# Reordered start-up schedule: preparation jobs, first-round softmax and layer-norm work across PE, ScalarE and VectorE

A Trainium2 kernel in raw Bass, reviewed for correctness before it was run.

## The reference

~~~python
import numpy as np
import jax
import jax.numpy as jnp
def _softmax(x, axis=-1):
    return jax.nn.softmax(x, axis=axis)
def _gelu(x):
    return jax.nn.gelu(x, approximate=True)
def _silu(x):
    return jax.nn.silu(x)
def _sigmoid(x):
    return jax.nn.sigmoid(x)
def _layernorm(x, axis=-1, eps=1e-05):
    m = jnp.mean(x, axis=axis, keepdims=True)
    v = jnp.var(x, axis=axis, keepdims=True)
    return (x - m) / jnp.sqrt(v + eps)
def _scatter_add(tgt, idx, src, axis=0):
    return tgt.at[idx].add(src)
def _segment_sum(src, seg, n):
    return jax.ops.segment_sum(src, seg, n)
kernel_name = 'mk_flamingo_gated_d1_seqx_r8_bda07d'
def setup_inputs(seed: int=0):
    np.random.seed(seed)
    _w = jnp.asarray
    def _rec_inputs():
        import jax
        import jax.numpy as jnp
        _rk = jax.random.key(seed)
        x = -9.806e-05 + 1 * jax.random.normal(jax.random.fold_in(_rk, 1), (16, 128, 128), jnp.float32)
        _lenS = 128 - jax.random.randint(jax.random.fold_in(_rk, 7), (16,), 0, max(1, 128 // 4) + 1, jnp.int32)
        _lenS2 = 77 - jax.random.randint(jax.random.fold_in(_rk, 8), (16,), 0, max(1, 77 // 4) + 1, jnp.int32)
        _ctx_1024P = jax.random.normal(jax.random.fold_in(_rk, 11), (16, 16, 128), jnp.float32)
        _ctx_1024c = jax.random.dirichlet(jax.random.fold_in(_rk, 511), 0.3 * jnp.ones((16,), jnp.float32), (16, 77))
        _ctx_1024t = jnp.einsum('bsk,bkd->bsd', _ctx_1024c, _ctx_1024P)
        _ctx_1024t = _ctx_1024t * jax.lax.rsqrt(jnp.mean(jnp.square(_ctx_1024t)) + 1e-12) * 0.953939
        ctx_1024 = -1.52775e-05 + 0.999936 * (_ctx_1024t + 0.3 * jax.random.normal(jax.random.fold_in(_rk, 611), (16, 77, 128), jnp.float32))
        _g = jax.random.normal(jax.random.fold_in(_rk, 9001), (2, 1), jnp.float32)
        _g = jnp.sign(_g) * jnp.maximum(jnp.abs(_g), 1.0) + (_g == 0) * 1.0
        g_xattn = _g[0]
        g_ffn = _g[1]
        return (x, ctx_1024, g_xattn, g_ffn)
    x, ctx_1024, g_xattn, g_ffn = _rec_inputs()
    def _L0_xattn_setup():
        import jax, jax.numpy as jnp
        import numpy as np
        D = 128
        NUM_ITERS = 3
        EPS = 1e-06
        SCALE = D ** (-0.5)
        def rmsnorm(x, w, eps=EPS):
            return x * jax.lax.rsqrt(jnp.mean(x * x, axis=-1, keepdims=True) + eps) * w
        def gru_cell(x, h, wih, whh, bih, bhh):
            gx = x @ wih.T + bih
            gh = h @ whh.T + bhh
            xr, xz, xn = jnp.split(gx, 3, axis=-1)
            hr, hz, hn = jnp.split(gh, 3, axis=-1)
            r = jax.nn.sigmoid(xr + hr)
            z = jax.nn.sigmoid(xz + hz)
            n = jnp.tanh(xn + r * hn)
            return (1.0 - z) * n + z * h
        key = jax.random.key(seed)
        ks = jax.random.split(key, 8)
        B, K, M, d = (8, 64, 512, D)
        w_std = d ** (-0.5)
        return {'slots': jax.random.normal(ks[0], (B, K, d), jnp.float32), 'P': jax.random.normal(ks[1], (B, M, d), jnp.float32), 'Wq': jax.random.normal(ks[2], (d, d), jnp.float32) * w_std, 'Wk': jax.random.normal(ks[3], (d, d), jnp.float32) * w_std, 'Wv': jax.random.normal(ks[4], (d, d), jnp.float32) * w_std, 'gru_wih': jax.random.normal(ks[5], (3 * d, d), jnp.float32) * w_std, 'gru_whh': jax.random.normal(ks[6], (3 * d, d), jnp.float32) * w_std, 'gru_bih': jnp.zeros((3 * d,), jnp.float32), 'gru_bhh': jnp.zeros((3 * d,), jnp.float32), 'slot_norm_w': jnp.ones((d,), jnp.float32), 'input_norm_w': jnp.ones((d,), jnp.float32)}
    _L0_xattn_all = _L0_xattn_setup()
    _L0_xattn_in = {k: v for k, v in _L0_xattn_all.items() if k in ('Wq', 'Wk', 'Wv', 'gru_wih', 'gru_whh', 'gru_bih', 'gru_bhh', 'slot_norm_w', 'input_norm_w')}
    del _L0_xattn_all
    def _L0_ffn_setup():
        import math
        import jax, jax.numpy as jnp
        import numpy as np
        B, T, H = (4, 256, 128)
        E, K, F = (8, 2, 256)
        CAP_FACTOR = 1.25
        def _moe_forward(x, Wg, W_in, W_out):
            b, t, h = x.shape
            xf = x.reshape(-1, h)
            S = xf.shape[0]
            C = int(math.ceil(K * S / E * CAP_FACTOR))
            logits = xf @ Wg
            probs = jax.nn.softmax(logits, axis=-1)
            top_vals, top_idx = jax.lax.top_k(probs, K)
            flat_idx = top_idx.T.reshape(-1)
            onehot = jax.nn.one_hot(flat_idx, E, dtype=jnp.int32)
            cum = jnp.cumsum(onehot, axis=0) - 1
            loc = jnp.take_along_axis(cum, flat_idx[:, None], axis=1)[:, 0]
            loc = loc.reshape(K, S).T
            keep = loc < C
            gates = top_vals * keep.astype(top_vals.dtype)
            denom = jnp.maximum(gates.sum(-1, keepdims=True), 1e-09)
            gates = gates / denom
            loc_c = jnp.where(keep, loc, C)
            e_flat = top_idx.reshape(-1)
            l_flat = loc_c.reshape(-1)
            xk = jnp.broadcast_to(xf[:, None, :], (S, K, h)).reshape(-1, h)
            xk = jnp.where(keep.reshape(-1, 1), xk, 0.0)
            buf = jnp.zeros((E, C + 1, h), x.dtype).at[e_flat, l_flat].set(xk)
            inp = buf[:, :C]
            hid = jnp.einsum('ech,ehf->ecf', inp, W_in)
            a, g = jnp.split(hid, 2, axis=-1)
            hid = jax.nn.gelu(a, approximate=False) * g
            out_e = jnp.einsum('ecf,efh->ech', hid, W_out)
            out_pad = jnp.concatenate([out_e, jnp.zeros((E, 1, h), out_e.dtype)], axis=1)
            gathered = out_pad[e_flat, l_flat].reshape(S, K, h)
            y = (gathered * gates[..., None]).sum(axis=1)
            return y.reshape(b, t, h)
        key = jax.random.key(seed)
        k1, k2, k3, k4 = jax.random.split(key, 4)
        x = jax.random.normal(k1, (B, T, H), dtype=jnp.float32)
        Wg = jax.random.normal(k2, (H, E), dtype=jnp.float32) * 0.02
        W_in = jax.random.normal(k3, (E, H, 2 * F), dtype=jnp.float32) * (1.0 / math.sqrt(H))
        W_out = jax.random.normal(k4, (E, F, H), dtype=jnp.float32) * (1.0 / math.sqrt(F))
        return {'x': x, 'Wg': Wg, 'W_in': W_in, 'W_out': W_out}
    _L0_ffn_all = _L0_ffn_setup()
    _L0_ffn_in = {k: v for k, v in _L0_ffn_all.items() if k in ('Wg', 'W_in', 'W_out')}
    del _L0_ffn_all
    return {'x': x, 'ctx_1024': ctx_1024, 'g_xattn': g_xattn, 'g_ffn': g_ffn, 'L0_xattn_Wq': _L0_xattn_in['Wq'], 'L0_xattn_Wk': _L0_xattn_in['Wk'], 'L0_xattn_Wv': _L0_xattn_in['Wv'], 'L0_xattn_gru_wih': _L0_xattn_in['gru_wih'], 'L0_xattn_gru_whh': _L0_xattn_in['gru_whh'], 'L0_xattn_gru_bih': _L0_xattn_in['gru_bih'], 'L0_xattn_gru_bhh': _L0_xattn_in['gru_bhh'], 'L0_xattn_slot_norm_w': _L0_xattn_in['slot_norm_w'], 'L0_xattn_input_norm_w': _L0_xattn_in['input_norm_w'], 'L0_ffn_Wg': _L0_ffn_in['Wg'], 'L0_ffn_W_in': _L0_ffn_in['W_in'], 'L0_ffn_W_out': _L0_ffn_in['W_out']}
def reference(x, ctx_1024, g_xattn, g_ffn, L0_xattn_Wq, L0_xattn_Wk, L0_xattn_Wv, L0_xattn_gru_wih, L0_xattn_gru_whh, L0_xattn_gru_bih, L0_xattn_gru_bhh, L0_xattn_slot_norm_w, L0_xattn_input_norm_w, L0_ffn_Wg, L0_ffn_W_in, L0_ffn_W_out):
    import jax
    import jax.numpy as jnp
    def _L0_xattn_ref(slots, P, Wq, Wk, Wv, gru_wih, gru_whh, gru_bih, gru_bhh, slot_norm_w, input_norm_w):
        import jax, jax.numpy as jnp
        import numpy as np
        D = 128
        NUM_ITERS = 3
        EPS = 1e-06
        SCALE = D ** (-0.5)
        def rmsnorm(x, w, eps=EPS):
            return x * jax.lax.rsqrt(jnp.mean(x * x, axis=-1, keepdims=True) + eps) * w
        def gru_cell(x, h, wih, whh, bih, bhh):
            gx = x @ wih.T + bih
            gh = h @ whh.T + bhh
            xr, xz, xn = jnp.split(gx, 3, axis=-1)
            hr, hz, hn = jnp.split(gh, 3, axis=-1)
            r = jax.nn.sigmoid(xr + hr)
            z = jax.nn.sigmoid(xz + hz)
            n = jnp.tanh(xn + r * hn)
            return (1.0 - z) * n + z * h
        Pn = rmsnorm(P, input_norm_w)
        k_proj = Pn @ Wk.T
        v_proj = Pn @ Wv.T
        for _ in range(NUM_ITERS):
            sn = rmsnorm(slots, slot_norm_w)
            q_proj = sn @ Wq.T
            scores = jnp.einsum('bkd,bmd->bkm', q_proj, k_proj) * SCALE
            attn = jax.nn.softmax(scores, axis=-2)
            attn = attn / (jnp.sum(attn, axis=-1, keepdims=True) + EPS)
            updates = jnp.einsum('bkm,bmd->bkd', attn, v_proj)
            slots = gru_cell(updates, slots, gru_wih, gru_whh, gru_bih, gru_bhh)
        return slots
    def _L0_ffn_ref(x, Wg, W_in, W_out):
        import math
        import jax, jax.numpy as jnp
        import numpy as np
        B, T, H = (4, 256, 128)
        E, K, F = (8, 2, 256)
        CAP_FACTOR = 1.25
        def _moe_forward(x, Wg, W_in, W_out):
            b, t, h = x.shape
            xf = x.reshape(-1, h)
            S = xf.shape[0]
            C = int(math.ceil(K * S / E * CAP_FACTOR))
            logits = xf @ Wg
            probs = jax.nn.softmax(logits, axis=-1)
            top_vals, top_idx = jax.lax.top_k(probs, K)
            flat_idx = top_idx.T.reshape(-1)
            onehot = jax.nn.one_hot(flat_idx, E, dtype=jnp.int32)
            cum = jnp.cumsum(onehot, axis=0) - 1
            loc = jnp.take_along_axis(cum, flat_idx[:, None], axis=1)[:, 0]
            loc = loc.reshape(K, S).T
            keep = loc < C
            gates = top_vals * keep.astype(top_vals.dtype)
            denom = jnp.maximum(gates.sum(-1, keepdims=True), 1e-09)
            gates = gates / denom
            loc_c = jnp.where(keep, loc, C)
            e_flat = top_idx.reshape(-1)
            l_flat = loc_c.reshape(-1)
            xk = jnp.broadcast_to(xf[:, None, :], (S, K, h)).reshape(-1, h)
            xk = jnp.where(keep.reshape(-1, 1), xk, 0.0)
            buf = jnp.zeros((E, C + 1, h), x.dtype).at[e_flat, l_flat].set(xk)
            inp = buf[:, :C]
            hid = jnp.einsum('ech,ehf->ecf', inp, W_in)
            a, g = jnp.split(hid, 2, axis=-1)
            hid = jax.nn.gelu(a, approximate=False) * g
            out_e = jnp.einsum('ecf,efh->ech', hid, W_out)
            out_pad = jnp.concatenate([out_e, jnp.zeros((E, 1, h), out_e.dtype)], axis=1)
            gathered = out_pad[e_flat, l_flat].reshape(S, K, h)
            y = (gathered * gates[..., None]).sum(axis=1)
            return y.reshape(b, t, h)
        return _moe_forward(x, Wg, W_in, W_out)
    x = x + jnp.tanh(g_xattn[0]) * _L0_xattn_ref(_layernorm(x, axis=-1), ctx_1024, L0_xattn_Wq, L0_xattn_Wk, L0_xattn_Wv, L0_xattn_gru_wih, L0_xattn_gru_whh, L0_xattn_gru_bih, L0_xattn_gru_bhh, L0_xattn_slot_norm_w, L0_xattn_input_norm_w)
    x = x + jnp.tanh(g_ffn[0]) * _L0_ffn_ref(_layernorm(x, axis=-1), L0_ffn_Wg, L0_ffn_W_in, L0_ffn_W_out)
    return x
_drawn_inputs = setup_inputs
def setup_inputs(seed=0):
    import zlib
    import numpy as np
    out = dict(_drawn_inputs(seed))
    spreads = {'L0_xattn_gru_bih': (0.0, 0.1),
     'L0_xattn_gru_bhh': (0.0, 0.1),
     'L0_xattn_slot_norm_w': (1.0, 0.2),
     'L0_xattn_input_norm_w': (1.0, 0.2)}
    factors = {}
    for name, (base, spread) in spreads.items():
        noise = np.random.default_rng([zlib.crc32(name.encode()), seed]).standard_normal(out[name].shape)
        drawn = base * np.exp(spread * noise) if base else spread * noise
        out[name] = jnp.asarray(drawn.astype(out[name].dtype))
    for name, factor in factors.items():
        out[name] = (out[name] * factor).astype(out[name].dtype)
    return out
~~~

## The kernel before

This version passed the check below.

Parts that the change does not touch are left out, as marked.

~~~python
from contextlib import ExitStack
import concourse.bass as bass
from concourse import mybir
F32 = mybir.dt.float32
F32R = mybir.dt.float32r
BF16 = mybir.dt.bfloat16
I32 = mybir.dt.int32
ALU = mybir.AluOpType
ACT = mybir.ActivationFunctionType
AX = mybir.AxisListType
P = 128
D = 128
K = 128
NUM_ITERS = 3
LN_EPS = 1e-5
RMS_EPS = 1e-6
ATTN_EPS = 1e-6
SCALE = D ** -0.5
GB = 4
GN = GB * K
TOPK = 2
def flamingo_block(nc, x, ctx_in, g_xattn, g_ffn, Wq, Wk, Wv, wih, whh, bih, bhh, slot_w, input_w, Wg, W_in, W_out,
                   out):
    B, _, _ = x.shape
    M = ctx_in.shape[1]
    E = Wg.shape[1]
    F = W_out.shape[1]
    G = B // GB
    NS = G * NUM_ITERS
    CAP = -(-TOPK * B * K * 5 // (4 * E))
    CH = CAP // P
    WIN = 2 * CAP
    PAY = 8
    ROW = D + PAY
    TOK1, PR, RK, EX1 = D, D + 1, D + 3, D + 5
    T = B * K
    FC = F // P
    NA = 3
    HALF = [(0, NA), (NA, CH)]
    NCT = [6, 5, 5]
    CT0 = [0, 6, 11]
    FAR = 1.0e5
    assert CAP % P == 0 and K == P and D == P and sum(NCT) == B
    with ExitStack() as st:
        def sb(name, shape, dt=F32):
            return st.enter_context(nc.sbuf_tensor(name, shape, dt))
        def sem(name):
            return st.enter_context(nc.semaphore(name))
        shares = nc.dram_tensor("shares", [TOPK * T, D], F32, kind="Internal").ap()
        late = nc.dram_tensor("late", [T, D], F32, kind="Internal").ap()
        windows = nc.dram_tensor("windows", [E * WIN, ROW], F32, kind="Internal").ap()
# ... lines 52 to 81 left out
        ctxT = sb("ctxT", [P, B, M])
        score_w = sb("score_w", [P, B, M + E])
        v_one = sb("v_one", [M, B, D + 1])
        csq = sb("csq", [M, B, D])
# ... lines 86 to 133 left out
        ex = sb("ex", [P, GB, E])
        pz = sb("pz", [P, GB])
        pinv = sb("pinv", [P, GB])
        nmr = sb("nmr", [P, B])
        prod = sb("prod", [P, GB, TOPK, E])
        brow = sb("brow", [P, GB, TOPK])
        far = sb("far", [P, GB, TOPK])
        dest_f = sb("dest_f", [P, GB, TOPK])
        dest = sb("dest", [P, B, TOPK], I32)
        cnt = sb("cnt", [P, E])
        start_f = sb("start_f", [P, E])
        start = sb("start", [P, E], I32)
        win = sb("win", [P, 2, CH, ROW])
        winT_hi, winT_lo = sb("winT_hi", [P, 2, CAP], F32R), sb("winT_lo", [P, 2, CAP], F32R)
        w_in_hi, w_in_lo = sb("w_in_hi", [P, 2, 2 * F], F32R), sb("w_in_lo", [P, 2, 2 * F], F32R)
        act_a = sb("act_a", [P, 2, NA * P])
        hid = sb("hid", [P, 2, FC, CAP])
        y = sb("y", [P, 2, CH, D])
        m_eq = sb("m_eq", [P, CH, E])
        m_t = sb("m_t", [P, CH])
        m_i = sb("m_i", [P, CH])
        m_d = sb("m_d", [P, CH])
        m_p = sb("m_p", [P, CH, TOPK])
        m_n = sb("m_n", [P, CH])
        m_a = sb("m_a", [P, CH])
        m_b = sb("m_b", [P, CH])
        m_g = sb("m_g", [P, 2, CH])
        m_z = sb("m_z", [P, CH])
        idx = sb("idx", [P, 2, CH], I32)
        bank = [st.enter_context(nc.psum_tensor(f"bank{i}", [P, 512], F32)) for i in range(8)]
        score_ps, turn_ps = bank[0], bank[1]
        hr_ps, hz_ps, hn_ps, xn_ps = bank[4:8]
        def rank_ps(g):
            return bank[3 if g else 0][:, 0:GB * TOPK * E]
        def state_of(g):
            return slotsT[:, g * GB:(g + 1) * GB, :].rearrange("p b k -> p (b k)")
        def upd_ps(j):
            return bank[2 + j // 2][:, (j % 2) * 256:(j % 2) * 256 + D + 1]
        names = ("ld_rows ld_wqk ld_wv ld_whh ld_wih ld_wg ld_g consts ident_ok pre_mm pre_act pre_dve cols_ok "
                 "csq_ok csum_ok cms_ok rstdc_ok st0_ok mv0_ok ve0_ok rs0_ok sq0_ok sqe_ok rstd_ready slots0_ok "
                 "hcols_ok biases_ok tg_ok vones_ok "
                 "upd_done upd_out updT_done updT_out state_turned stats_sum sms_ready scores_done scores_out "
                 "scoresT_done nmaxraw_ok nmax_ready exp_done zinv_ok probs_ready asum_ok ainv_ok hn_done hn_out "
                 "r_gate z_gate n_gate r_done z_done rhn_ok narg_ready cand_ready diff_ok gdiff_ok state_ready "
                 "x1_ready st1_ok mv1_ok ve1_ok rs1_ok rows_ready lg_done logit_ok centre_ok wgc_ok std0_ok xw_ok nmr_ok ft earg_ok ex_ok "
                 "oh_ok before_ok rank_out rank_done dest_ok cnt_done start_ok zeroed prefilled scattered "
                 "win_read0 win_read1 winT_done winT_ok unit_done gelu_done hid_done outA_done outB_done "
                 "moe idx_ok gate_ok y_ready shared0 shared1 late_sent sum_ok out_ready stored ld_win0 ld_win1 ld_wout0 ld_wout1 gate_step w_hi_ok upd_lo_ok hi_ok split_ok w_in_hi_ok w_in_ok winT_hi_ok").split()
        S = {n: sem(n) for n in names}
        ld_late = [sem(f"ld_late{g}") for g in range(G)]
        ld_share = [sem(f"ld_share{g}") for g in range(G)]
        ld_ctx = [sem(f"ld_ctx{c}") for c in range(3)]
        ld_x = [sem(f"ld_x{g}") for g in range(G)]
        block = st.enter_context(nc.Block())
        jobs = [("ctxT", 0, 1, "act"), ("params", 0, 0, "dve"), ("slots0T", 0, 4, "act"), ("score_w", 0, 5, "dve"),
                ("ctxT", 1, 2, "act"), ("ctxT", 2, 3, "act"), ("router", 0, 6, "dve"), ("v", 0, 7, "dve"),
                ("slots0T", 1, 4, "act"), ("whhT", 0, 5, "dve"), ("wihT", 0, 6, "dve"), ("v", 1, 2, "dve"),
                ("score_w", 1, 3, "dve"), ("slots0T", 2, 4, "act"), ("v", 2, 7, "dve"), ("score_w", 2, 5, "dve"),
                ("v", 3, 6, "dve"), ("slots0T", 3, 4, "act")]
        FIRST = 7
        SECOND = 13
        def taken(i):
            return S["pre_" + jobs[i][3]], sum(j[3] == jobs[i][3] for j in jobs[:i + 1])
        def job(what, part):
            return [j[:2] for j in jobs].index((what, part))
        UNITS = 2 * FC
        LINKS = 9
        def later(e, first=2):
            return not isinstance(e, int) or e >= first
        def load_shares(eng, g):
            for k, dst in enumerate((slots0, x_tok)):
                r0 = k * T + g * GN
                eng.dma_start(dst[:, g * GB:(g + 1) * GB, :], shares[r0:r0 + GN, :].rearrange("(b p) d -> p b d", p=P))\
                    .then_inc(ld_share[g], 16)
        def load_late(eng, g):
            eng.dma_start(late_in[:, g * GB:(g + 1) * GB, :], late[g * GN:(g + 1) * GN, :]
                          .rearrange("(b p) d -> p b d", p=P)).then_inc(ld_late[g], 16)
        def store_out(eng, g):
            eng.wait_ge(S["out_ready"], g + 1)
            eng.dma_start(out[g * GB:(g + 1) * GB].rearrange("b p d -> p b d"),
                          x1[:, g * GB:(g + 1) * GB, :]).then_inc(S["stored"], 16)
        @block.sync
        def _(sp):
            def load_ctx(c):
                c0, n = CT0[c], NCT[c]
                sp.dma_start(ctx_tok[:, c0:c0 + n, :], ctx_in[c0:c0 + n].rearrange("b m d -> m b d"))\
                    .then_inc(ld_ctx[c], 16)
            load_ctx(0)
            sp.dma_start(wk_sb[:], Wk).then_inc(S["ld_wqk"], 16)
            sp.dma_start(wq_sb[:], Wq).then_inc(S["ld_wqk"], 16)
            for i, v in enumerate((slot_w, input_w)):
                sp.dma_start(prow[6 + i:7 + i, :], v.rearrange("(a p) -> a p", a=1)).then_inc(S["ld_rows"], 16)
            sp.dma_start(wv_sb[:], Wv).then_inc(S["ld_wv"], 16)
            sp.dma_start(wg_sb[:], Wg).then_inc(S["ld_wg"], 16)
            load_ctx(1)
            load_ctx(2)
            sp.dma_start(whh_sb[:], whh.rearrange("(c p) d -> p c d", p=P)).then_inc(S["ld_whh"], 16)
            sp.dma_start(wih_sb[:], wih.rearrange("(c p) d -> p c d", p=P)).then_inc(S["ld_wih"], 16)
            for i, v in enumerate((g_xattn, g_ffn)):
                sp.dma_start(gts[:, i:i + 1], v.rearrange("(a b) -> a b", a=1).to_broadcast([P, 1]))\
                    .then_inc(S["ld_g"], 16)
            for e in range(2):
                sp.dma_start(win_w[:, e, :], W_in[e]).then_inc(S[f"ld_win{e}"], 16)
                sp.dma_start(wout_w[:, e], W_out[e].rearrange("(c p) h -> p c h", p=P)).then_inc(S[f"ld_wout{e}"], 16)
            sp.wait_ge(S["consts"], 4)
            for e in range(E):
                dst = windows[e * WIN + CAP:(e + 1) * WIN, :].rearrange("(p c) r -> p (c r)", c=CH)
                sp.dma_start(dst, zeros[:]).then_inc(S["zeroed"], 16)
            for g in range(G):
                for dst in (shares[g * GN:(g + 1) * GN], shares[T + g * GN:T + (g + 1) * GN],
                            late[g * GN:(g + 1) * GN]):
                    sp.dma_start(dst.rearrange("(p c) d -> p (c d)", c=GB), zeros[:, 0:GN])\
                        .then_inc(S["prefilled"], 16)
            sp.wait_ge(S["start_ok"], 1)
# ... lines 248 to 282 left out
        def _(pool):
# ... lines 284 to 323 left out
            def split_first(g):
                pool.wait_ge(*taken(job("slots0T", g)))
                split_state(g, g)
            rstd_x(0)
# ... lines 328 to 386 left out
        def _(act):
# ... lines 388 to 397 left out
            def context_squares(g):
# ... lines 399 to 402 left out
                last.then_inc(S["csum_ok"], 1)
            def take(i):
                what, part, bk, who = jobs[i]
                act.wait_ge(S["pre_mm"], i + 1)
                if what == "ctxT":
                    b0, n = CT0[part], NCT[part]
                    src, dst = bank[bk][:, 0:n * M], ctxT[:, b0:b0 + n, :].rearrange("p b m -> p (b m)")
                elif what == "slots0T":
                    src = bank[bk][:]
                    dst = slotsT[:, part * GB:(part + 1) * GB, :].rearrange("p b k -> p (b k)")
                else:
                    src, hi = bank[bk][:, 0:3 * D], {"whhT": whh_hi, "wihT": wih_hi}[what]
                    nc.scalar.activation(hi[:].rearrange("p c d -> p (c d)"), src, ACT.Copy)\
                        .then_inc(S["w_hi_ok"], 1)
# ... lines 417 to 419 left out
            for i in (0, 2, 4, 5):
                take(i)
            context_squares(1)
            for i in (8, 9):
                take(i)
            def exps(s, g):
                par = g % 2
                act.wait_ge(S["nmax_ready"], s + 1)
                if not isinstance(s, int) or s >= 2:
                    act.wait_ge(S["upd_done"], s - 1)
                for j in range(GB):
                    b = g * GB + j
                    last = nc.scalar.activation(probs[:, par, j, :], turn_ps[0:M, j * K:(j + 1) * K], ACT.Exp,
                                                bias=nmax[:, j:j + 1], scale=rstd_c[:, b:b + 1],
                                                accum_out=zsum[:, j:j + 1])
                last.then_inc(S["exp_done"], 1)
            def stats(s):
                act.wait_ge(S["state_turned"], s - 1)
                act.wait_ge(S["sms_ready"], s - 2)
                for j in range(GB):
                    last = nc.scalar.activation(sjunk[:, j, :], turn_ps[:, j * D:(j + 1) * D], ACT.Square,
                                                accum_out=ssum[:, j:j + 1])
                last.then_inc(S["stats_sum"], 1)
            def candidate(s):
                act.wait_ge(S["narg_ready"], s + 1)
                if not isinstance(s, int) or s >= 1:
                    act.wait_ge(S["state_ready"], s)
                nc.scalar.activation(cand[:], narg[:], ACT.Tanh, bias=cols[:, 2:3]).then_inc(S["cand_ready"], 1)
            def step(s, g, with_stats=True, with_next=True):
                if with_stats:
                    stats(s)
                if not isinstance(s, int) or s >= 1:
                    candidate(s - 1)
                act.wait_ge(S["updT_done"], s + 1)
                if not isinstance(s, int) or s >= 1:
                    act.wait_ge(S["n_gate"], s)
                nc.scalar.activation(upd_hi[:], bank[2][:], ACT.Copy).then_inc(S["updT_out"], 1)
                if with_next:
                    exps(s + 1, (g + 1) % G)
                act.wait_ge(S["hn_done"], s + 1)
                if not isinstance(s, int) or s >= 1:
                    act.wait_ge(S["rhn_ok"], s)
                nc.scalar.activation(hnb[:], hn_ps[:], ACT.Identity, bias=hcols[:, 5:6], scale=0.5)\
                    .then_inc(S["hn_out"], 1)
                act.wait_ge(S["r_gate"], s + 1)
                nc.scalar.activation(tr[:], hr_ps[:], ACT.Tanh, bias=rzb[:, 0:1], scale=0.5).then_inc(S["r_done"], 1)
                act.wait_ge(S["z_gate"], s + 1)
                if not isinstance(s, int) or s >= 1:
                    act.wait_ge(S["gdiff_ok"], s)
                nc.scalar.activation(tz[:], hz_ps[:], ACT.Tanh, bias=rzb[:, 1:2], scale=0.5).then_inc(S["z_done"], 1)
            def rows(g):
                act.wait_ge(S["nmr_ok"], g + 1)
                for b in range(g * GB, (g + 1) * GB):
                    last = nc.scalar.activation(rows_sb[:, b, 0:D], x1[:, b, :], ACT.Identity,
                                                bias=nmr[:, b:b + 1], scale=rs1[:, b:b + 1])
                last.then_inc(S["rows_ready"], 1)
            def route_exp(g):
                act.wait_ge(S["earg_ok"], g + 1)
                act.wait_ge(S["rs1_ok"], g + 1)
                for j in range(GB):
                    last = nc.scalar.activation(ex[:, j, :], earg[:, j, :], ACT.Exp,
                                                scale=rs1[:, g * GB + j:g * GB + j + 1], accum_out=pz[:, j:j + 1])
                last.then_inc(S["ex_ok"], 1)
            exps(0, 0)
            take(10)
            context_squares(2)
            context_squares(3)
            take(13)
            take(17)
            act.wait_ge(S["biases_ok"], 1)
            act.wait_ge(S["ld_g"], 32)
            act.wait_ge(S["tg_ok"], 1)
            nc.scalar.activation(tg[:], gts[:], ACT.Tanh).then_inc(S["tg_ok"], 1)
            for s in range(2):
                step(s, s, with_stats=False)
            with act.Fori(2, NS - 2, G) as s0:
                for k in range(G):
                    step(s0 + k, (k + 2) % G)
            step(NS - 2, 2, with_stats=False)
            rows(0)
            route_exp(0)
            step(NS - 1, 3, with_stats=False, with_next=False)
            rows(1)
            route_exp(1)
            candidate(NS - 1)
            for g in range(2, G):
                rows(g)
                route_exp(g)
            def rows_hi(e, h):
                act.wait_ge(S["winT_done"], e + 1)
                nc.scalar.activation(winT_hi[:, h, 0:4 * P], bank[4][:], ACT.Copy)
                nc.scalar.activation(winT_hi[:, h, 4 * P:CAP], bank[5][:, 0:CAP - 4 * P], ACT.Copy)\
                    .then_inc(S["winT_hi_ok"], 1)
            def weights_hi(h, dmas):
                act.wait_ge(S[f"ld_win{h}"], dmas)
                nc.scalar.activation(w_in_hi[:, h, :], win_w[:, h, :], ACT.Copy).then_inc(S["w_in_hi_ok"], 1)
            def expert(e0, h, units0, dma0, last=False):
                for u in range(UNITS):
                    half = u // FC
                    n = (HALF[half][1] - HALF[half][0]) * P
                    q = units0 + (h * UNITS + u)
                    act.wait_ge(S["unit_done"], q + 1)
                    if later(q):
                        act.wait_ge(S["hid_done"], q - 1)
                    nc.scalar.activation(act_a[:, u % 2, 0:n], bank[2 * (u % 2)][:, 0:n], ACT.Gelu)\
                        .then_inc(S["gelu_done"], 1)
                    if u == FC - 1 and not last:
                        rows_hi(e0 + (h + 1), 1 - h)
                    if u == FC and not last:
                        weights_hi(1 - h, dma0 + (16 + 16 * h))
                act.wait_ge(S["gate_ok"], e0 + (h + 1))
                for half, (c0, c1) in enumerate(HALF):
                    act.wait_ge(S["outB_done" if half else "outA_done"], e0 + (h + 1))
                    if half == 0 and later(e0):
                        act.wait_ge(S[f"shared{h}"], dma0 * CH)
                    for c in range(c0, c1):
                        last_y = nc.scalar.activation(y[:, h, c, :], bank[6 + half][:, (c - c0) * D:(c - c0 + 1) * D],
                                                      ACT.Copy, scale=m_g[:, h, c:c + 1])
                    last_y.then_inc(S["y_ready"], 1)
            weights_hi(0, 16)
            rows_hi(0, 0)
# ... lines 541 to 555 left out
        def _(pe):
            def prepare(i):
# ... lines 558 to 568 left out
                elif what == "ctxT":
                    pe.wait_ge(S["ident_ok"], 2)
                    pe.wait_ge(ld_ctx[part], 16)
                    for n in range(NCT[part]):
                        last = nc.tensor.transpose(bank[bk][:, n * M:(n + 1) * M], ctx_tok[:, CT0[part] + n, :],
                                                   ident[0:M, 0:M])
                elif what == "slots0T":
                    pe.wait_ge(S["slots0_ok"], part + 1)
                    for j in range(GB):
                        last = nc.tensor.transpose(bank[bk][:, j * K:(j + 1) * K], slots0[:, part * GB + j, :],
                                                   ident[:])
                elif what == "router":
                    pe.wait_ge(S["ld_wg"], 16)
                    pe.wait_ge(S["centre_ok"], 1)
                    last = nc.tensor.matmul(bank[bk][:, 0:E], centre[:], wg_sb[:], start=True, stop=True)
                elif what == "score_w":
                    pe.wait_ge(*taken(job("params", 0)))
                    pe.wait_ge(*taken(job("ctxT", part)))
# ... lines 587 to 597 left out
                else:
                    pe.wait_ge(S["ld_" + what[:3]], 16)
                    w = {"whhT": whh_sb, "wihT": wih_sb}[what]
                    for c in range(3):
                        last = nc.tensor.transpose(bank[bk][:, c * D:(c + 1) * D], w[:, c, :], ident[:])
                last.then_inc(S["pre_mm"], 1)
            def score(s, g):
# ... lines 605 to 608 left out
                for j in range(GB):
                    b = g * GB + j
                    last = nc.tensor.matmul(score_ps[:, j * (M + E):(j + 1) * (M + E)], slotsT[:, b, :], score_w[:, b, :],
                                            start=True, stop=True)
                last.then_inc(S["scores_done"], 1)
# ... lines 614 to 640 left out
                nc.tensor.matmul(out, w_hi, x_lo, start=False, stop=False)
                return nc.tensor.matmul(out, w_lo, x_hi, start=False, stop=stop)
            def of_state(out, c, g, stop):
                hi, lo = (t[:, g * GB:(g + 1) * GB, :].rearrange("p b k -> p (b k)") for t in (state_hi, state_lo))
                return product(out[:], whh_hi[:, c, :], whh_lo[:, c, :], hi, lo, True, stop)
            def of_update(out, c, start):
                return product(out[:], wih_hi[:, c, :], wih_lo[:, c, :], upd_hi[:], upd_lo[:], start, True)
            def gate_hn(s, g):
                pe.wait_ge(S["split_ok"], s + 1)
                if not isinstance(s, int) or s >= 1:
                    pe.wait_ge(S["hn_out"], s)
                of_state(hn_ps, 2, g, True).then_inc(S["hn_done"], 1)
            def gates_h(s, g):
                if not isinstance(s, int) or s >= 1:
                    pe.wait_ge(S["r_done"], s)
                of_state(hr_ps, 0, g, False)
                if not isinstance(s, int) or s >= 1:
                    pe.wait_ge(S["z_done"], s)
                of_state(hz_ps, 1, g, False)
            def gates_x(s):
                pe.wait_ge(S["upd_lo_ok"], s + 1)
                of_update(hr_ps, 0, False).then_inc(S["r_gate"], 1)
                of_update(hz_ps, 1, False).then_inc(S["z_gate"], 1)
                if not isinstance(s, int) or s >= 1:
                    pe.wait_ge(S["narg_ready"], s)
                of_update(xn_ps, 2, True).then_inc(S["n_gate"], 1)
            def logits(g):
                pe.wait_ge(S["state_ready"], NS - G + g + 1)
                pe.wait_ge(S["scores_out"], NS)
                if g:
                    pe.wait_ge(S["logit_ok"], g)
                    pe.wait_ge(S["rank_out"], 1)
                for j in range(GB):
                    last = nc.tensor.matmul(bank[0][:, 384 + j * E:384 + (j + 1) * E], slotsT[:, g * GB + j, :],
                                            score_w[:, 0, M:M + E], start=True, stop=True)
                last.then_inc(S["lg_done"], 1)
            def ranks(g):
                W = TOPK * E
                o = rank_ps(g)
                now = oh[:, g % 2].rearrange("p t k e -> p (t k e)")
                pe.wait_ge(S["before_ok"], g + 1)
                if g:
                    pe.wait_ge(S["rank_out"], g)
                pe.wait_ge(S["oh_ok"], g + 1)
                nc.tensor.matmul(o, ones_b[:], before[:, g, :].unsqueeze(1).to_broadcast([P, GB, W]),
                                 start=True, stop=False)
                for j in range(1, GB):
                    for k in range(j, GB):
                        nc.tensor.matmul(o[:, k * W:(k + 1) * W], ones_b[:], now[:, (j - 1) * W:j * W],
                                         start=False, stop=False, skip_group_check=True)
                nc.tensor.matmul(o, tri[:], now, start=False, stop=True).then_inc(S["rank_done"], 1)
            for i in range(FIRST):
                prepare(i)
            pe.wait_ge(*taken(job("slots0T", 0)))
            pe.wait_ge(*taken(job("router", 0)))
            score(0, 0)
            for i in range(FIRST, FIRST + 3):
                prepare(i)
            turn_scores(0, None)
            for i in range(FIRST + 3, SECOND):
                prepare(i)
            pe.wait_ge(*taken(job("slots0T", 1)))
            pe.wait_ge(*taken(job("score_w", 1)))
            score(1, 1)
            def rest():
                for i in range(SECOND, len(jobs)):
                    prepare(i)
                pe.wait_ge(*taken(len(jobs) - 1))
                pe.wait_ge(*taken(job("v", 3)))
            def step(s, g, stats_before, more=True):
                if not isinstance(s, int) or s >= 2:
                    pe.wait_ge(S["exp_done"], s + 1)
                    turn_state(s - 2, (g - 2) % G)
                update(s, g)
                turn_scores(s + 1, stats_before)
                if isinstance(s, int) and s == 0:
                    rest()
                if more:
                    score(s + 2, (g + 2) % G)
                turn_update(s)
                gate_hn(s, g)
                gates_h(s, g)
                gates_x(s)
            for s in range(2):
                step(s, s, None)
            with pe.Fori(2, NS - 2, G) as s0:
                for k in range(G):
                    step(s0 + k, (k + 2) % G, (S["stats_sum"], s0 + (k - 1)))
            step(NS - 2, 2, (S["x1_ready"], 1), more=False)
            logits(0)
            ranks(0)
            s, g = NS - 1, 3
            pe.wait_ge(S["exp_done"], NS)
            turn_state(s - 2, 1)
            update(s, g)
            gate_hn(s, g)
            turn_update(s)
            logits(1)
            gates_h(s, g)
            ranks(1)
            gates_x(s)
            pe.wait_ge(S["x1_ready"], 2)
            turn_state(NS - 2, 2)
            logits(2)
            ranks(2)
            pe.wait_ge(S["x1_ready"], 3)
            turn_state(NS - 1, 3)
            logits(3)
            ranks(3)
            pe.wait_ge(S["before_ok"], G + 1)
            nc.tensor.matmul(bank[7][:, 0:E], ones_b[:], before[:, G, 0:E], start=True, stop=True)\
                .then_inc(S["cnt_done"], 1)
            def turn_window(e, h, dmas):
                pe.wait_ge(S[f"win_read{h}"], dmas)
                if later(e, 1):
                    pe.wait_ge(S["winT_ok"], e)
# ... lines 757 to 805 left out
        def _(dve):
# ... lines 807 to 810 left out
            nc.vector.memset(v_one[:, :, D:D + 1], 1.0).then_inc(S["vones_ok"], 1)
            def norm_x(g):
                dve.wait_ge(ld_x[g], 16)
                for b in range(g * GB, (g + 1) * GB):
# ... lines 815 to 829 left out
            def apply_x(g):
# ... lines 831 to 836 left out
                nc.vector.tensor_tensor(std0[:, c], ve0[:, c], rs0[:, c], ALU.mult).then_inc(S["std0_ok"], 1)
            def take(i):
                what, part, bk, who = jobs[i]
                dve.wait_ge(S["pre_mm"], i + 1)
                if what in ("whhT", "wihT"):
                    hi, lo = {"whhT": (whh_hi, whh_lo), "wihT": (wih_hi, wih_lo)}[what]
                    dve.wait_ge(S["w_hi_ok"], 1 if what == "whhT" else 2)
                    nc.vector.tensor_tensor(lo[:].rearrange("p c d -> p (c d)"), bank[bk][:, 0:3 * D],
                                            hi[:].rearrange("p c d -> p (c d)"), ALU.subtract)\
                        .then_inc(S["pre_dve"], 1)
                elif what == "router":
                    nc.vector.tensor_copy(score_w[:, :, M:M + E], bank[bk][:, 0:E].unsqueeze(1)
                                          .to_broadcast([P, B, E])).then_inc(S["pre_dve"], 1)
                elif what == "params":
# ... lines 851 to 854 left out
                    nc.vector.tensor_scalar(mT[:], bank[bk][:, 256:384], cols[:, 7:8], SCALE, ALU.mult, ALU.mult)\
                        .then_inc(S["pre_dve"], 1)
                elif what == "score_w":
                    b0, n = CT0[part], NCT[part]
                    nc.vector.tensor_scalar(score_w[:, b0:b0 + n, 0:M],
                                            bank[bk][:, 0:n * M].rearrange("p (b m) -> p b m", m=M), cols[:, 6:7],
                                            None, ALU.mult).then_inc(S["pre_dve"], 1)
# ... lines 862 to 878 left out
            def neg_max(s, g):
# ... lines 880 to 885 left out
                nc.vector.tensor_tensor(nmax[:], nmax_raw[:], rstd_c[:, g * GB:(g + 1) * GB], ALU.mult)\
                    .then_inc(S["nmax_ready"], 1)
            def norm_probs(s, g):
                dve.wait_ge(S["exp_done"], s + 1)
                nc.vector.reciprocal(zinv[:], zsum[:]).then_inc(S["zinv_ok"], 1)
# ... lines 891 to 939 left out
            def step(s, g, x_round=None):
# ... lines 941 to 948 left out
                if not isinstance(s, int) or s >= 2:
                    mean_squares(s)
                norm_probs(s + 1, (g + 1) % G)
                reset_gate(s)
            n_ft = [0]
# ... lines 954 to 980 left out
                q = g % 2
                dve.wait_ge(S["lg_done"], g + 1)
                dve.wait_ge(S["consts"], 8)
                dve.wait_ge(S["xw_ok"], g + 1)
                nc.vector.scalar_tensor_tensor(logit[:], bank[0][:, 384:384 + GB * E]
                                               .rearrange("p (t e) -> p t e", e=E), tg[:, 0:1],
                                               xw[:, 0, g * GB:(g + 1) * GB, :], ALU.mult, ALU.add)\
                    .then_inc(S["logit_ok"], 1)
                dve.wait_ge(S["logit_ok"], g + 1)
                for j in range(GB):
                    last = nc.vector.max(srt[:, j, :], logit[:, j, :])
                link(last)
                for j in range(GB):
                    last = nc.vector.max_index(who[:, j, :], srt[:, j, :], logit[:, j, :])
                link(last)
                nc.vector.tensor_tensor(oh[:, q], eid[:].unsqueeze(1).unsqueeze(1).to_broadcast([P, GB, TOPK, E]),
                                        bc(who[:, :, 0:TOPK], E), ALU.is_equal).then_inc(S["oh_ok"], 1)
                nc.vector.tensor_tensor(earg[:], srt[:], srt[:, :, 0:1].to_broadcast([P, GB, E]), ALU.subtract)\
                    .then_inc(S["earg_ok"], 1)
                nc.vector.tensor_scalar(brow[:], who[:, :, 0:TOPK], float(WIN), CAP - 1.0, ALU.mult, ALU.add)
                dve.wait_ge(S["oh_ok"], g + 1)
                link(nc.vector.tensor_reduce(osum[:], oh[:, q].rearrange("p t k e -> p (k e) t"), AX.X, ALU.add))
                nc.vector.tensor_tensor(before[:, g + 1, :], before[:, g, :], osum[:], ALU.add)\
                    .then_inc(S["before_ok"], 1)
                nc.vector.tensor_copy(rows_sb[:, g * GB:(g + 1) * GB, EX1], who[:, :, 1])
            def route(g):
                c = slice(g * GB, (g + 1) * GB)
                rk = rows_sb[:, c, RK:RK + TOPK]
                dve.wait_ge(S["rank_done"], g + 1)
                nc.vector.tensor_tensor(prod[:], oh[:, g % 2], rank_ps(g)
                                        .rearrange("p (t k e) -> p t k e", k=TOPK, e=E), ALU.mult)\
                    .then_inc(S["rank_out"], 1)
                dve.wait_ge(S["rank_out"], g + 1)
                link(nc.vector.tensor_reduce(rk, prod[:], AX.X, ALU.add))
                nc.vector.tensor_scalar(far[:], rk, float(CAP), FAR, ALU.is_ge, ALU.mult)
                nc.vector.tensor_tensor(dest_f[:, :, 0], brow[:, :, 0], rk[:, :, 0], ALU.subtract)
                link(nc.vector.scalar_tensor_tensor(dest_f[:, :, 1], rk[:, :, 1], 1.0, brow[:, :, 1], ALU.add,
                                                    ALU.add))
                nc.vector.tensor_tensor(dest[:, c, :], dest_f[:], far[:], ALU.add)
            def probabilities(g):
                c = slice(g * GB, (g + 1) * GB)
                dve.wait_ge(S["ex_ok"], g + 1)
                link(nc.vector.reciprocal(pinv[:], pz[:]))
                nc.vector.tensor_tensor(rows_sb[:, c, PR:PR + TOPK], ex[:, :, 0:TOPK], bc(pinv[:], TOPK), ALU.mult)\
                    .then_inc(S["dest_ok"], 1)
            norm_x(0)
            apply_x(0)
            take(1)
            norm_x(1)
            take(3)
            take(6)
            apply_x(1)
            scale_scores(0, 0, x_round=0)
            norm_x(2)
            dve.wait_ge(S["rstdc_ok"], 1)
            neg_max(0, 0)
            norm_x(3)
            dve.wait_ge(S["vones_ok"], 2)
            take(7)
            nc.vector.tensor_scalar(hcols[:], cols[:, 0:6], 0.5, None, ALU.mult).then_inc(S["hcols_ok"], 1)
            take(9)
            apply_x(2)
            norm_probs(0, 0)
            for i in (10, 11, 12):
                take(i)
            dve.wait_ge(S["hcols_ok"], 1)
            nc.vector.tensor_tensor(rzb[:], hcols[:, 0:2], hcols[:, 3:5], ALU.add).then_inc(S["biases_ok"], 1)
            scale_scores(1, 1, x_round=0)
            norm_update(0)
            apply_x(3)
            neg_max(1, 1)
            for i in (14, 15, 16):
                take(i)
            low_update(0)
            norm_probs(1, 1)
            reset_gate(0)
            step(1, 1, x_round=0)
            with dve.Fori(2, NS - 2, G) as s0:
                later_round = dve.snap((s0 - 2) // G)
                for k in range(G):
                    step(s0 + k, (k + 2) % G, x_round=later_round if k == 0 else None)
            s, g = NS - 2, 2
            scale_scores(s + 1, 3)
            cand_arg(s - 1)
            residual(0)
            norm_update(s)
            neg_max(s + 1, 3)
            low_update(s)
            new_state(s - 1, 1)
            norm_probs(s + 1, 3)
            reset_gate(s)
            moments(0)
            choose(0)
            shift(0)
            route(0)
            s, g = NS - 1, 3
            cand_arg(s - 1)
            residual(1)
            norm_update(s)
            moments(1)
            probabilities(0)
            choose(1)
            low_update(s)
            state_diff(s - 1, 2)
            new_state(s - 1, 2)
            reset_gate(s)
            shift(1)
            route(1)
            cand_arg(s)
            residual(2)
            probabilities(1)
            moments(2)
            choose(2)
            state_diff(s, 3)
            new_state(s, 3)
            route(2)
            shift(2)
            residual(3)
            moments(3)
            probabilities(2)
            choose(3)
# ... lines 1102 to 1209 left out
_INS = ["x", "ctx_1024", "g_xattn", "g_ffn", "L0_xattn_Wq", "L0_xattn_Wk", "L0_xattn_Wv", "L0_xattn_gru_wih",
        "L0_xattn_gru_whh", "L0_xattn_gru_bih", "L0_xattn_gru_bhh", "L0_xattn_slot_norm_w",
        "L0_xattn_input_norm_w", "L0_ffn_Wg", "L0_ffn_W_in", "L0_ffn_W_out"]
def kernel(**inputs):
# ... lines 1214 to 1219 left out
    for name in _INS:
        a = _np.ascontiguousarray(inputs[name])
        arrays[f"in_{name}_dram"] = a
        args.append(nc.dram_tensor(f"in_{name}_dram", a.shape, _mybir.dt.from_np(a.dtype), kind="ExternalInput").ap())
    shape = inputs["x"].shape
    args.append(nc.dram_tensor("out_0_dram", shape, _mybir.dt.float32, kind="ExternalOutput").ap())
# ... lines 1226 to 1229 left out
~~~

## The change

The change shortens the start-up path to the first attention rounds. `score_w` part 1 moves ahead of the `wihT` and `v` part 1 jobs, so the second group's scores can start sooner, and the first scores are turned before the `whhT` transposes. On VectorE, `norm_x(3)` is deferred and `norm_probs(0, 0)` moves ahead of `apply_x(2)`, so the first probabilities come out earlier. The job indices in the engines' `take` and `prepare` calls follow the new table.

~~~diff
--- before.py
+++ after.py
@@ -186,10 +186,10 @@
         ld_x = [sem(f"ld_x{g}") for g in range(G)]
         block = st.enter_context(nc.Block())
         jobs = [("ctxT", 0, 1, "act"), ("params", 0, 0, "dve"), ("slots0T", 0, 4, "act"), ("score_w", 0, 5, "dve"),
                 ("ctxT", 1, 2, "act"), ("ctxT", 2, 3, "act"), ("router", 0, 6, "dve"), ("v", 0, 7, "dve"),
-                ("slots0T", 1, 4, "act"), ("whhT", 0, 5, "dve"), ("wihT", 0, 6, "dve"), ("v", 1, 2, "dve"),
-                ("score_w", 1, 3, "dve"), ("slots0T", 2, 4, "act"), ("v", 2, 7, "dve"), ("score_w", 2, 5, "dve"),
+                ("slots0T", 1, 4, "act"), ("whhT", 0, 5, "dve"), ("score_w", 1, 3, "dve"), ("wihT", 0, 6, "dve"),
+                ("v", 1, 2, "dve"), ("slots0T", 2, 4, "act"), ("v", 2, 7, "dve"), ("score_w", 2, 5, "dve"),
                 ("v", 3, 6, "dve"), ("slots0T", 3, 4, "act")]
         FIRST = 7
         SECOND = 13
         def taken(i):
@@ -480,9 +480,9 @@
                     last = nc.scalar.activation(ex[:, j, :], earg[:, j, :], ACT.Exp,
                                                 scale=rs1[:, g * GB + j:g * GB + j + 1], accum_out=pz[:, j:j + 1])
                 last.then_inc(S["ex_ok"], 1)
             exps(0, 0)
-            take(10)
+            take(11)
             context_squares(2)
             context_squares(3)
             take(13)
             take(17)
@@ -693,12 +693,12 @@
                 prepare(i)
             pe.wait_ge(*taken(job("slots0T", 0)))
             pe.wait_ge(*taken(job("router", 0)))
             score(0, 0)
-            for i in range(FIRST, FIRST + 3):
+            for i in range(FIRST, FIRST + 2):
                 prepare(i)
             turn_scores(0, None)
-            for i in range(FIRST + 3, SECOND):
+            for i in range(FIRST + 2, SECOND):
                 prepare(i)
             pe.wait_ge(*taken(job("slots0T", 1)))
             pe.wait_ge(*taken(job("score_w", 1)))
             score(1, 1)
@@ -1033,17 +1033,18 @@
             scale_scores(0, 0, x_round=0)
             norm_x(2)
             dve.wait_ge(S["rstdc_ok"], 1)
             neg_max(0, 0)
-            norm_x(3)
             dve.wait_ge(S["vones_ok"], 2)
             take(7)
             nc.vector.tensor_scalar(hcols[:], cols[:, 0:6], 0.5, None, ALU.mult).then_inc(S["hcols_ok"], 1)
             take(9)
+            take(10)
+            norm_x(3)
+            norm_probs(0, 0)
             apply_x(2)
-            norm_probs(0, 0)
-            for i in (10, 11, 12):
-                take(i)
+            take(11)
+            take(12)
             dve.wait_ge(S["hcols_ok"], 1)
             nc.vector.tensor_tensor(rzb[:], hcols[:, 0:2], hcols[:, 3:5], ALU.add).then_inc(S["biases_ok"], 1)
             scale_scores(1, 1, x_round=0)
             norm_update(0)
~~~

## The check

The check is the build for the chip, then a run in the instruction-level simulator with its race detector on. The run must end, and the outputs must be finite and agree with the reference within bounds. The ways it can end:

A. it passes
B. a data race: two accesses to the same memory (SBUF, PSUM or DRAM) that nothing orders, a PSUM bank conflict among them
C. a semaphore race: a wait that different increments can meet, or an increment or clear that is not ordered with a wait and can change what the wait sees
D. deadlock or hang: instructions wait on each other for ever, whether the build finds the cycle, the simulator stops, or the run times out
E. NaN or inf turns up in an output or on the way
F. wrong values: finite, but they differ from the reference by more than the check allows
G. a read of memory that was never written or still holds another tile's data, or an access out of bounds
H. the build refuses the kernel: no space, an operand or instruction that the hardware rules do not allow, or a check of the builder such as low-precision accumulation
I. the chip stops the program with an error

## The review, before the run

**Job table.** Jobs 0–9 and 13–17 keep their places. The new order is 10 = `score_w` 1 (bank 3), 11 = `wihT` (bank 6), 12 = `v` 1 (bank 2). PE prepares 7–8, turns scores 0, then prepares 9–12, so every index is prepared once and in order. ScalarE's `take(10)` becomes `take(11)`, which is `wihT`. VectorE takes 7, 9, 10, 11, 12. Every `pre_mm >= i + 1` wait therefore still names its own job.

**`w_hi_ok`.** `whhT` is still first and `wihT` second, so the thresholds 1 and 2 hold. Bank 6 is read first by ScalarE and then by VectorE, ordered by that semaphore.

**Deadlock.**
- ScalarE's `take(9)` now needs a job that PE prepares after `turn_scores(0, None)`.
- That turn should need only VectorE's `scale_scores(0, 0)`, which comes before VectorE's `take(7)` and `take(9)`.
- ScalarE then reaches `exps(0, 0)`, which needs `neg_max(0, 0)`, also earlier on VectorE.
- `take(10)` needs PE job 10, which needs ScalarE's jobs 4 and 5, both done early.
- `norm_x(3)` now sits behind `take(9)` and `take(10)`. The Pool order is not shown, but its consumer `apply_x(3)` is much later. No cycle is visible.

**Counted meaning of `taken`.** `taken(i)` is a position in the engine's own `pre_act` or `pre_dve` count, so one wait also covers every earlier job of that engine.
- Before the change, VectorE's jobs up to `score_w` 1 were 1, 3, 6, 7, 9, 10, 11, 12. `pe.wait_ge(*taken(job("score_w", 1)))` meant `pre_dve >= 8`, which also covered `v` 1.
- Now they are 1, 3, 6, 7, 9, 10, and the same line means `pre_dve >= 6`. `wihT` (7) and `v` 1 (8) are no longer covered.

**Bank 2, the least trusted place.** `v` 1 is computed into bank 2 and evacuated by VectorE's `take(12)`. The next PE writer of bank 2 is `update(0, 0)`, through `upd_ps(j)` = `bank[2 + j // 2]`. Its j = 0 and j = 1 outputs occupy columns 0–128 and 256–384, inside the four 128-column products of `v` 1.

- PE runs `prepare(12)`, waits for `pre_dve >= 6`, runs `score(1, 1)`, and then `step(0, 0, None)` opens with `update(s, g)`.
- That update needs the probabilities of round 0, which come from `norm_probs(0, 0)`. VectorE now runs `norm_probs(0, 0)`, `apply_x(2)`, `take(11)`, `take(12)`, so the probabilities can be ready well before bank 2 has been read.
- The broad wait `pe.wait_ge(*taken(job("v", 3)))` sits in `rest()`, which `step` calls after `update` and `turn_scores`. It is too late for this write.
- The old version also ran `norm_probs(0, 0)` before its takes, but `pre_dve >= 8` ahead of `score(1, 1)` closed the hole.

The body of `update` is not shown. A natural wait there on `v` 0 gives `pre_dve >= 4`, and one on `probs_ready` does not reach `take(12)`. Only a wait that reaches `take(12)` would help, and the old code had no need of one. The visible code relies on cumulative counts elsewhere too: `score(0, 0)` waits for `router` and not for `score_w` 0.

The result is a PE write against a VectorE read of one bank and the same bytes, with nothing ordering them. The Trainium skill's PSUM page says such simultaneous access collides rather than being arbitrated. The simulator would probably also leave wrong `v_one` values for batches 4–7, but the race detector should speak first.

**Found safe.**
- Bank 3: `score_w` 1 is taken at `pre_dve` 6, which PE waits for, and it also precedes `norm_probs`.
- Bank 6: `wihT` is followed by `v` 3 and then `hn_ps`. The latter comes after `rest()`, whose `v` 3 wait covers job 11.
- Bank 5: `whhT` is followed by `score_w` 2, with the job order unchanged.
- `update(1, 1)` reads `v_one` part 1 after `rest()`.
- `score(1, 1)` needs batches 4–7, that is, `score_w` parts 0 and 1; count 6 covers both.
- The `norm_x` and `apply_x` calls keep their group order, so their counters stay aligned.
- Shapes, dtypes and arithmetic are unchanged.

Chances: A 9%, B 81%, C 1%, D 4%, E 1%, F 3%, G 1%, H 0%, I 0%.

Forecast: B.

## The result

The version failed with a data race.

~~~text
PsumBankConflict: PSUM bank conflict (core 0): PE WRITE(bank2) and the earlier DVE READ(bank2) both use PSUM bank 2, partitions 0-31, and nothing orders them: the earlier instruction is DVE instruction #83 and engine PE is only synchronized with DVE instructions through #76. Two engines may not access one 2048-byte PSUM bank within the same 32-partition quadrant at the same time, reads included and whether or not their bytes overlap (here partitions 0-76 on DVE and 0-127 on PE): the bank is one single-ported RAM per partition and the hardware does not arbitrate. On trn2 the NEFF runs to completion and NRT reports TRAINIUM_NC_ERROR_TYPE_PSUM_COLLISION (NRT_EXEC_COMPLETED_WITH_ERR, code 1004), a colliding read can return corrupted data and a colliding Activation or DVE write is mostly dropped; measured for every pairing of a PE write, an Activation read or write and a DVE read or write in one block, clean across quadrants and across banks. Order the two with a semaphore wait, or put them on different banks. (neuron-cc's scheduler fences such pairs, in a pass concourse does not run; Tile serializes the accesses to each PSUM bank.)
Prior Instruction I-2188 : DVE TensorTensor wait:S[rstdc_ok]>=2 out=[dt.float32@v_one_set+516:[[2064, 77], [129, 4], [1, 128]]] in=[dt.float32@bank2_set:[[512, 77], [1, 512]], dt.float32@rstd_c_set+4:[[16, 77], [1, 4], [0, 128]]] op=AluOpType.mult  update:S[pre_dve]++1
Current Instruction I-1196 :  PE Matmult wait:S[probs_ready]>=1 out=[dt.float32@bank2_set:[[512, 128], [1, 129]]] in=[dt.float32@v_one_set:[[2064, 77], [1, 129]], dt.float32@probs_set:[[1024, 77], [1, 128]]] start_tensor_calc=True stop_tensor_calc=True tile_size=(128, 128) tile_position=(0, 0) 
~~~

## The repair

A later version passed the same check. Against the failing version:

~~~diff
--- before.py
+++ after.py
@@ -182,19 +182,19 @@
         S = {n: sem(n) for n in names}
         ld_late = [sem(f"ld_late{g}") for g in range(G)]
         ld_share = [sem(f"ld_share{g}") for g in range(G)]
         ld_ctx = [sem(f"ld_ctx{c}") for c in range(3)]
         ld_x = [sem(f"ld_x{g}") for g in range(G)]
         block = st.enter_context(nc.Block())
         jobs = [("ctxT", 0, 1, "act"), ("params", 0, 0, "dve"), ("slots0T", 0, 4, "act"), ("score_w", 0, 5, "dve"),
                 ("ctxT", 1, 2, "act"), ("ctxT", 2, 3, "act"), ("router", 0, 6, "dve"), ("v", 0, 7, "dve"),
                 ("slots0T", 1, 4, "act"), ("whhT", 0, 5, "dve"), ("score_w", 1, 3, "dve"), ("wihT", 0, 6, "dve"),
-                ("v", 1, 2, "dve"), ("slots0T", 2, 4, "act"), ("v", 2, 7, "dve"), ("score_w", 2, 5, "dve"),
+                ("v", 1, 7, "dve"), ("slots0T", 2, 4, "act"), ("v", 2, 7, "dve"), ("score_w", 2, 5, "dve"),
                 ("v", 3, 6, "dve"), ("slots0T", 3, 4, "act")]
         FIRST = 7
         SECOND = 13
         def taken(i):
             return S["pre_" + jobs[i][3]], sum(j[3] == jobs[i][3] for j in jobs[:i + 1])
         def job(what, part):
             return [j[:2] for j in jobs].index((what, part))
         UNITS = 2 * FC
         LINKS = 9
~~~

## Why

**The fault.** `v` part 1 was left in bank 2 while the wait that had protected that bank shrank. The PE stream has `pe.wait_ge(*taken(job("score_w", 1)))` ahead of `score(1, 1)`. `taken` returns a position: `sum(j[3] == jobs[i][3] for j in jobs[:i + 1])`.

- Before the change the "dve" jobs ran 1, 3, 6, 7, 9, 10 (`wihT`), 11 (`v` 1), 12 (`score_w` 1). The line meant `pre_dve` >= 8, and position 7 was the evacuation of `v` 1.
- After it they run 1, 3, 6, 7, 9, 10 (`score_w` 1), 11 (`wihT`), 12 (`v` 1). The same text means `pre_dve` >= 6, while `v` 1 makes it 8.

The order of events:

1. PE runs `prepare(12)`, which puts `v` 1 into bank 2.
2. PE passes the wait at count 6, runs `score(1, 1)` and enters `step(0, 0, None)`. In that trip `turn_state` is skipped, so `update(0, 0)` comes first.
3. `update` writes `upd_ps(0)`, which is `bank[2][:, 0:129]`, after the wait `S[probs_ready]>=1`.
4. VectorE runs `norm_probs(0, 0)`, `apply_x(2)`, `take(11)`, `take(12)` in that order. The probabilities therefore say nothing about `take(12)`.
5. `rest()` has a wait on `v` 3 that would cover `v` 1, but it stands after `update` and `turn_scores`.

The message fits. The prior instruction reads all 512 columns of bank 2 and writes `v_one_set+516`. Since 516 is 4 × 129, this is batches 4–7, that is `v` 1. It raises `S[pre_dve]`. The current instruction is a PE matmul of 129 columns into bank 2, waiting on `S[probs_ready]>=1`. PE is "only synchronized with DVE instructions through #76", and the read is #83.

`norm_probs(0, 0)` also came before these takes in the old version. The count of 8 closed the gap there, so the cause is the job order and not the VectorE reordering alone.

**The repair.** Its only changed line puts `("v", 1, 7, "dve")` in place of `("v", 1, 2, "dve")`. By `upd_ps`, `update` writes banks 2 and 3, so `update(0, 0)` no longer meets the pending read. Bank 3 is safe, because `score_w` 1 is itself position 6.

Bank 7 now holds `v` 0, `v` 1 and `v` 2 in turn. In the code shown, its first use after the preparation jobs is `xn_ps` in `gates_x(0)`. That follows `rest()`, whose `pe.wait_ge(*taken(job("v", 3)))` covers all three.

This removes the conflict itself rather than hiding it, and it keeps the new early start of the scores. No line of the repair is unrelated.

A wait of `taken(job("v", 1))` before `update(0, 0)` should also order the two accesses, at the price of holding PE until `take(12)`. That is not run.

**Not settled.** Which instruction is #76 is not shown. The lines in `prepare` that order the reuse of bank 7 between the three `v` jobs are not shown either; the passing run is the evidence that they do.

## On a chip

Yes, if the timing brings the two accesses together: the Trainium skill's PSUM page states that two engines on one bank and quadrant at once raise a collision error, and that colliding reads mostly return wrong data. By the code, the matmuls into `upd_ps(0)` and `upd_ps(1)`, if they landed before `take(12)`, would also overwrite the `v` products of batches 4 and 6, and the first column of 5 and 7, before they are copied out. No hardware run is shown.

## The review in hindsight

The review was right in letter, bank and instruction pair. The deciding step was to evaluate `taken` with both tables instead of reading the wait by its name: "Now they are 1, 3, 6, 7, 9, 10, and the same line means `pre_dve >= 6`." It then placed `rest()` after `update` and saw that VectorE's `norm_probs(0, 0)` precedes `take(12)`. Each link agrees with the message.

It also asked whether the left-out body of `update` could hold the missing wait, and argued that the old code had no need of one. The matmul in the message shows only the `probs_ready` wait.

One remark went further than the evidence: "The simulator would probably also leave wrong `v_one` values for batches 4–7". The tool lists the VectorE read as the earlier access and stops there, so no wrong value is shown.

## What to carry to other kernels

Where a wait counts positions in a shared job list, reordering the list can change what such a wait covers even though its text stays the same. Recompute each threshold in the old and new tables, and list the jobs that have dropped out of it. For each of those, find the next access to its PSUM bank by another engine, and the readers of what the job wrote, and the wait that orders each; judge PSUM by bank rather than by address. If no wait orders the bank's reuse, moving the job to a bank that the next writer does not use can be an alternative to a new wait, but the earlier and later users of that bank must then be checked in the same way.
